# A change to a kernel

A Trainium2 kernel in raw Bass. Each change is traced through the code before it is run; then its result is given, and at the end why.

## The inputs

From the reference program:

~~~python
kernel_name = 'mk_prb_d1_jaxref_r4_c3cc49'
_drawn_inputs = setup_inputs
def setup_inputs(seed: int=0):
    np.random.seed(seed)
    _w = jnp.asarray
    def _L0_attn_setup():
        import jax, jax.numpy as jnp
        import numpy as np
        N_HEAD = 16
        N_EMBED = 512
        N_BLOCK = 512
        THETA = 10000.0
        def _rope_cos_sin(n_head, head_dim):
            freqs = THETA ** (-(jnp.arange(0, head_dim, 2, dtype=jnp.float32) / head_dim))
            t = jnp.arange(n_head, dtype=jnp.float32)
            ang = jnp.outer(t, freqs)
            return (jnp.cos(ang)[None, :, None, :], jnp.sin(ang)[None, :, None, :])
        def _apply_rope(x, cos, sin):
            B, H, T, hd = x.shape
            xp = x.reshape(B, H, T, hd // 2, 2)
            a, b = (xp[..., 0], xp[..., 1])
            out = jnp.stack([a * cos - b * sin, a * sin + b * cos], axis=-1)
            return out.reshape(B, H, T, hd)
        key = jax.random.key(seed)
        ks = jax.random.split(key, 5)
        E = N_EMBED
        x = jax.random.normal(ks[0], (2, 512, E), dtype=jnp.float32)
        s = 1.0 / np.sqrt(E)
        w_attn = jax.random.normal(ks[1], (E, 3 * E), dtype=jnp.float32) * s
        b_attn = jnp.zeros((3 * E,), dtype=jnp.float32)
        w_proj = jax.random.normal(ks[2], (E, E), dtype=jnp.float32) * s
        b_proj = jnp.zeros((E,), dtype=jnp.float32)
        return {'x': x, 'w_attn': w_attn, 'b_attn': b_attn, 'w_proj': w_proj, 'b_proj': b_proj}
    _L0_attn_in = _L0_attn_setup()
    def _L0_ffn_setup():
        import jax, jax.numpy as jnp
        import numpy as np
        TOP_K = 2
        key = jax.random.key(seed)
        k1, k2, k3, k4 = jax.random.split(key, 4)
        B, S, H, I, E = (2, 256, 512, 352, 8)
        hidden_states = jax.random.normal(k1, (B, S, H), dtype=jnp.float32)
        gate_w = jax.random.normal(k2, (E, H), dtype=jnp.float32) * (1.0 / np.sqrt(H))
        w1 = jax.random.normal(k3, (E, 2 * I, H), dtype=jnp.float32) * (1.0 / np.sqrt(H))
        w2 = jax.random.normal(k4, (E, H, I), dtype=jnp.float32) * (1.0 / np.sqrt(I))
        return {'hidden_states': hidden_states, 'gate_w': gate_w, 'w1': w1, 'w2': w2}
    _L0_ffn_in = _L0_ffn_setup()
    _d = {'L0_attn_x': _L0_attn_in['x'], 'L0_attn_w_attn': _L0_attn_in['w_attn'], 'L0_attn_b_attn': _L0_attn_in['b_attn'], 'L0_attn_w_proj': _L0_attn_in['w_proj'], 'L0_attn_b_proj': _L0_attn_in['b_proj'], 'L0_ffn_gate_w': _L0_ffn_in['gate_w'], 'L0_ffn_w1': _L0_ffn_in['w1'], 'L0_ffn_w2': _L0_ffn_in['w2']}
    _x0 = _d['L0_attn_x']
    _d['L0_attn_x'] = jax.random.normal(jax.random.fold_in(jax.random.key(seed), 1), (2, 1024, 512), dtype=_x0.dtype)
    del _x0
    return _d
def setup_inputs(seed=0):
    import zlib
    import numpy as np
    out = dict(_drawn_inputs(seed))
    spreads = {'L0_attn_b_attn': (0.0, 0.8), 'L0_attn_b_proj': (0.0, 0.1)}
    factors = {}
    for name, (base, spread) in spreads.items():
        noise = np.random.default_rng([zlib.crc32(name.encode()), seed]).standard_normal(out[name].shape)
        drawn = base * np.exp(spread * noise) if base else spread * noise
        out[name] = jnp.asarray(drawn.astype(out[name].dtype))
    for name, factor in factors.items():
        out[name] = (out[name] * factor).astype(out[name].dtype)
    return out
~~~

## The kernel

This version passes the check below. Parts that the changes do not touch are left out, as marked.

~~~python
import concourse.bass as bass
from concourse import mybir
import itertools
from contextlib import ExitStack
F32 = mybir.dt.float32
F32R = mybir.dt.float32r
BF16 = mybir.dt.bfloat16
U32 = mybir.dt.uint32
I32 = mybir.dt.int32
ALU = mybir.AluOpType
ACT = mybir.ActivationFunctionType
AX = mybir.AxisListType
P = 128
B, S, D = 2, 1024, 512
T = B * S
H, HD = 16, 32
DK = D // P
CH = 512
NCH = T // CH
TPC = CH // P
NT = T // P
E, I, TOPK = 8, 352, 2
# ... lines 23 to 28 left out
SLOT_TILES = T * TOPK // P + E - 1
XW = D + 2
PAIR = 2
VW = H // PAIR * (PAIR + 1) * HD
CLEARS = 5
CLEAR_TILES = -(-SLOT_TILES // (NCH * CLEARS)) * NCH * CLEARS
# ... lines 35 to 40 stand in the diff
    def __init__(self, nc, ctx):
        self.nc, self.ctx = nc, ctx
    def sbuf(self, name, shape, dtype):
        return self.ctx.enter_context(self.nc.sbuf_tensor(name, shape, dtype))
    def psum(self, name, shape, dtype=F32):
        return self.ctx.enter_context(self.nc.psum_tensor(name, shape, dtype))
    def sem(self, name):
        return self.ctx.enter_context(self.nc.semaphore(name))
def project_qkv(nc, keep, scratch, x, w_attn, bias_qk, bias_qk_pair, bias_v, gate_t, rope_cos, rope_sin,
                rope_cos_col, rope_sin_col):
    ctx = ExitStack()
    with ctx:
        m = Memory(nc, ctx)
        HALF = D // 2
        GATE = 2 * D + HALF
        WC = 3 * D + E
        w_lo = m.sbuf("w_lo", [P, DK, WC], F32R)
        w_hi = m.sbuf("w_hi", [P, DK, WC], F32R)
# ... lines 59 to 81 left out
        rows = keep["x_rows"]
        ident = m.sbuf("ident", [P, P], F32)
# ... lines 84 to 96 left out
        RING = 6
# ... lines 98 to 139 left out
        def _(sp):
            def load_x(c):
                sp.dma_start(rows[:, c * TPC:(c + 1) * TPC, 0:D], x_view[c]).then_inc(x_in[c], 16)
# ... lines 143 to 168 left out
        def _(pool):
# ... lines 170 to 196 left out
        def _(act):
# ... lines 198 to 213 left out
            def qk_high(i):
                lo, hi = parts[1 + i]
# ... lines 216 to 257 left out
        def _(dve):
# ... lines 259 to 287 left out
            def qk_cos(i):
                lo, hi = parts[1 + i]
# ... lines 290 to 292 left out
            def qk_sum(i, k):
                lo, hi = parts[1 + i]
# ... lines 295 to 298 left out
            def qk_low(i, k):
                lo, hi = parts[1 + i]
# ... lines 301 to 330 left out
            def choose(c):
# ... lines 332 to 349 left out
                tiles = slice(c * TPC, (c + 1) * TPC)
                V.tensor_tensor(keep["both"][:, tiles, :], mask[:, 0], mask[:, 1], ALU.add)
# ... lines 352 to 366 left out
            for a in range(TPC // 2, TPC):
                V.tensor_scalar(rows[:, a, 0:D], rows[:, a, 0:D], mean_var[:, a, 0:1], rstd[:, a:a + 1],
                                ALU.subtract, ALU.mult).then_inc(xn_done, 1)
# ... lines 370 to 375 left out
            for k in range(DK):
                dve.wait_ge(wv_hi_done, k + 1)
                V.tensor_tensor(w_lo[:, k, 2 * D:WC], w_raw[:, k, 2 * D:WC], as_f32(w_hi[:, k, 2 * D:WC]),
                                ALU.subtract).then_inc(wv_done, 1)
                turned_low(0, k)
            qk_cos(0)
            for c in range(NCH):
# ... lines 383 to 391 left out
                for i in range(QK_TILES):
# ... lines 393 to 396 left out
                    V.scalar_tensor_tensor(st_lo[:, j % STG, :], bank_of("qk", c, i)[:], bias_rot[:, i:i + 1],
                                           as_f32(st_hi[:, j % STG, :]), ALU.add, ALU.subtract).then_inc(st_ready, 1)
# ... lines 399 to 412 left out
        def _(pe):
            def claim(*use):
                at = number_of[use]
# ... lines 416 to 418 left out
                if kind == "turn":
                    pe.wait_ge(xt_done, c * DK + i + 1)
# ... lines 421 to 431 left out
            def value_terms(c, v, k):
                a, half = V_HALVES[v]
                cols = slice(GATE + E, WC) if half else slice(2 * D, GATE + E)
                out = bank_of("v", c, v)[:, 0:cols.stop - cols.start]
                hi, lo = xt_hi[c % 2][:, k, a * P:(a + 1) * P], xt_lo[c % 2][:, k, a * P:(a + 1) * P]
# ... lines 437 to 439 left out
            def values(c, group):
                for k in range(DK):
                    if c == 0:
                        pe.wait_ge(wv_done, k + 1)
                    pe.wait_ge(xt_done, c * DK + k + 1)
# ... lines 445 to 450 left out
            def queries_keys(c, i):
                claim("qk", c, i)
                out = bank_of("qk", c, i)[:]
                cols = slice(i * P, (i + 1) * P)
                for k in range(DK):
                    if c == 0 and i % NG == 0:
                        pe.wait_ge(wqk_done, i // NG * DK + k + 1)
# ... lines 458 to 463 left out
            for c in range(NCH):
# ... lines 465 to 469 left out
                        values(c, [v])
                for i in range(QK_TILES):
# ... lines 472 to 496 stand in the diff
    slots_done, owners_done = m.sem("slots_done"), m.sem("owners_done")
    def pool_part(pool):
        nc.gpsimd.iota(iota_rows[:], pattern=[[P, NT]], base=0, channel_multiplier=0,
                       allow_small_or_imprecise_dtypes=True).then_inc(consts, 1)
        nc.gpsimd.iota(iota_tile[:], pattern=[[1, SLOT_TILES]], base=0, channel_multiplier=0,
# ... lines 502 to 508 left out
    def pe_part(pe):
        pe.wait_ge(consts, 4)
        rows = both[:].rearrange("p a e -> p (a e)")
        nc.tensor.matmul(rank_ps[:, 0:NT * E], before[:], rows, start=True, stop=True).then_inc(counted, 1)
        nc.tensor.matmul(total_ps[:, 0:NT * E], ones[:], rows, start=True, stop=True).then_inc(counted, 1)
    def dve_part(dve):
# ... lines 515 to 525 left out
        at, step = 0, 1
        while step < NT:
            now, then = prefix[1 - at], prefix[at]
            link(V.tensor_tensor(now[:, NT // 2:, :], then[:, NT // 2:, :], then[:, NT // 2 - step:NT // 2 - step + NT, :], ALU.add))
            at, step = 1 - at, 2 * step
# ... lines 531 to 546 left out
        V.tensor_copy(keep["slot"][:], slot_f[:]).then_inc(slots_done, 1)
    def dve_owners(dve):
# ... lines 549 to 558 left out
        V.tensor_copy(keep["tile_expert"][:], owner[:, 1, :])
        link(V.tensor_scalar(owner[:, 0, :], owner[:, 1, :], float(RING_E), -float(RING_E), ALU.is_ge, ALU.mult))
        link(V.tensor_tensor(slot_of[:], owner[:, 1, :], owner[:, 0, :], ALU.add))
        link(V.tensor_scalar(owner[:, 0, :], owner[:, 1, :], float(2 * RING_E), -float(RING_E), ALU.is_ge, ALU.mult))
        link(V.tensor_tensor(slot_of[:], slot_of[:], owner[:, 0, :], ALU.add))
        V.tensor_copy(keep["tile_slot"][:], slot_of[:])
# ... lines 565 to 586 stand in the diff
        carrier = m.sbuf("carrier_y", [P, 2], F32)
        gu = [[m.psum(f"gu{r}{j}", [P, CH]) for j in range(2)] for r in range(2)]
        turn_ps, hid_ps = m.psum("turn_ps", [P, CH]), m.psum("hid_ps", [P, CH])
        down = [m.psum(f"down{r}", [P, CH]) for r in range(2)]
        ident_done, pool_chain = m.sem("ident3_done"), m.sem("pool_chain3")
        weights_in = [m.sem(f"weights_in{e}") for e in range(E)]
        expert_ready = m.sem("expert_ready")
        proj_full, res_done = m.sem("proj_full"), m.sem("res_done")
        rows_in = [m.sem(f"rows_in{r}") for r in range(2)]
        tag_in = [m.sem(f"tag_in{r}") for r in range(2)]
        acc_started = keep["acc_started"]
# ... lines 598 to 603 stand in the diff
        in_rows = scratch["routed"].rearrange("(a p) d -> a p d", p=P)
        acc_rows = scratch["acc"][0:T, :].rearrange("(a p) (g t) -> a p g t", p=P, t=P)
        block = ctx.enter_context(nc.Block())
        def run_tiles(engine, tile, tail=1):
            for i in range(4):
                tile(i, i % 2, i // 2)
            with engine.Fori(2, (SLOT_TILES - tail) // 2) as pairs:
# ... lines 611 to 614 left out
        def past(i, least):
            return not isinstance(i, int) or i >= least
        def early(i):
            return isinstance(i, int) and i < 2
        @block.sync
# ... lines 620 to 630 stand in the diff
                    sp.wait_ge(res_done, 3 * e)
                load_weights(e)
            for e in range(RING_E):
                announce(e)
            for e in range(RING_E, E):
                end = sp.value_load(keep["expert_end"][0:1, e - RING_E:e - RING_E + 1], min_val=1, max_val=SLOT_TILES + 1)
# ... lines 637 to 639 left out
            sp.wait_ge(added, 16 * SLOT_TILES)
            for b in range(B):
                sp.dma_start(out[b], scratch["acc"][b * S:(b + 1) * S, :]).then_inc(stored, 16)
            sp.wait_ge(stored, 16 * B)
        @block.gpsimd
        def _(pool):
            nc.gpsimd.memset(ident[:], 0.0).then_inc(pool_chain, 1)
            pool.wait_ge(pool_chain, 1)
            nc.gpsimd.affine_select(out=ident[:], in_=ident[:], compare_op=ALU.not_equal, fill=1.0, base=0,
                                    pattern=[[-1, P]], channel_multiplier=1).then_inc(ident_done, 1)
            def load_tag(i, r):
                pool.dma_start(tag[:, r:r + 1, :], in_rows[bass.ds(i, 1), :, D:XW].rearrange("a p d -> p a d")).then_inc(tag_in[r], 16)
            def tile(i, r, half):
                pool.wait_ge(y_read, i + 2)
                if past(i, 1):
                    pool.wait_ge(added, i * 16)
                if past(i, 2):
                    pool.wait_ge(carried, i - 1)
                nc.gpsimd.tensor_tensor(carrier[:, r:r + 1], ident[:, 0:1], ident[:, 0:1], ALU.mult).then_inc(carried, 1)
# ... lines 659 to 665 left out
            pool.wait_ge(added, 16 * SLOT_TILES)
        @block.scalar
        def _(act):
            def load_rows(i, r):
                act.dma_start(rows[:, r:r + 1, :], in_rows[bass.ds(i, 1), :, 0:D].rearrange("a p d -> p a d")).then_inc(rows_in[r], 16)
            def rows_to_sbuf(i, r):
# ... lines 672 to 678 stand in the diff
                if not early(i):
                    act.wait_ge(added, i * 16 - 16)
                nc.scalar.activation(y[:, r, :], down[r][:], ACT.Copy, scale=tag[:, r, 1:2]).then_inc(y_read, 1)
            def tile(i, r, half):
                if past(i, 2):
                    y_to_sbuf(i - 2, r, half - 1)
                act.wait_ge(gu_full, i * 2 + 1)
# ... lines 686 to 691 stand in the diff
                    load_rows(i + 3, 1 - r)
            act.sem_inc(y_read, 1)
# ... lines 694 to 696 left out
            nc.scalar.activation(warm[:], ident[:, 0:1], ACT.Silu).then_inc(warmed, 1)
            for a in range(LATE):
                if a == LATE - 1:
                    rows_to_sbuf(0, 0)
                    load_rows(2, 0)
                at = EARLY + a
# ... lines 703 to 708 stand in the diff
        def _(dve):
            for a in range(LATE):
                at = EARLY + a
# ... lines 712 to 733 stand in the diff
                pe.wait_ge(rows_in[r], (half + 1) * 16)
                if not (isinstance(i, int) and i == 0):
                    pe.wait_ge(turned_read, i)
# ... lines 737 to 747 stand in the diff
                if not (isinstance(i, int) and i == 0):
                    pe.wait_ge(hid_read, i)
# ... lines 750 to 763 stand in the diff
            def slot_of(i):
                return pe.value_load(keep["tile_slot"][0:1, bass.ds(i, 1)], min_val=0, max_val=RING_E - 1)
            def tile(i, r, half):
                if past(i, 2):
                    before = slot_of(i - 2)
                e, slot = expert_of(i), slot_of(i)
                if past(i, 2):
                    down_product(i - 2, r, before)
                pe.wait_ge(turned_read, i + 1)
                if past(i, 2):
                    pe.wait_ge(hidden_done, i - 1)
# ... lines 775 to 784 left out
            for a in range(LATE):
                at = EARLY + a
# ... lines 787 to 790 left out
                for g in range(NG):
                    last = nc.tensor.matmul(gu[a % 2][a // 2 % 2][:], o_t[:, g, at * P:(at + 1) * P], wp[:, g, :],
                                            start=(g == 0), stop=(g == NG - 1))
                last.then_inc(proj_full, 1)
            run_tiles(pe, tile)
# ... lines 796 to 802 stand in the diff
    TQ = S // P
    NC = S // CH
    STACK = 3 * HD + 2
    HIGH_STEP = 8
    FIRST_LOAD = 4
    SENT_PER_ROUND = 5
# ... lines 809 to 814 stand in the diff
    diagonals = [k for k, (c, j) in enumerate(steps) if j >= c * TPC]
    units = [(h, t, c) for h in range(PAIR) for t in range(TQ) for c in range(t // TPC + 1)]
    NU = len(units)
    BATCH = 2
    NB = NS // BATCH
    PER = NU // NB
    RING = 3
# ... lines 822 to 834 left out
    for slot in range(-LEAD, SLOTS):
# ... lines 836 to 841 left out
    with ctx:
# ... lines 843 to 856 left out
        ident = m.sbuf("ident2", [P, P], F32)
# ... lines 858 to 860 left out
        o_t = keep["o_t"]
        res = keep["x_rows"][:, :, 0:D]
        bp = m.sbuf("bp_early", [P, D], F32)
        scores_t = [m.psum(f"scores_t{r}", [P, CH]) for r in range(RING)]
# ... lines 865 to 870 stand in the diff
        masked = m.sem("probs_masked")
        blank, consts, minus_ones = m.sem("blank"), m.sem("consts"), m.sem("minus_ones")
# ... lines 873 to 888 left out
        acc_rows = scratch["acc"][0:T, :].rearrange("(a p) (g t) -> a p g t", p=P, t=P)
        QK_LOADS = 6
        OUTS = 2 * PAIR
        def stack_rows(name):
# ... lines 893 to 899 stand in the diff
        def span_of(n):
            i, g = set_of(n)
# ... lines 902 to 904 left out
        def last_stage_uses(span):
            last = PAIRS * (span + 1) * NC
            return [(slot, (last - 1 - slot) // STAGES + 1) for slot in range(STAGES)]
        def set_heads(n):
# ... lines 909 to 914 stand in the diff
            at, name = ((hi0, "qk_hi"), (lo, "qk_lo"), (hi1, "qk_hi"))[number]
            queue.dma_start(as_f32(stack[at * HD:(at + 1) * HD, :, :]),
                            stack_rows(name)[r, :, heads, b * S:(b + 1) * S]).then_inc(qk_in[i], 16)
        def load_v(queue, n):
            i, b, heads = set_heads(n)
            queue.dma_start(v_st[i][:].rearrange("p a h d -> p (a h d)"),
                            scratch["v"][b, heads.start // PAIR].rearrange("p a n -> p (a n)")).then_inc(v_in[i], 16)
        @block.sync
        def _(sp):
            def rows(n):
                i, _ = set_of(n)
                sp.wait_ge(row_lo_done, n + 1)
                for at, row in ((3 * HD, row_hi), (3 * HD + 1, row_lo)):
                    sp.dma_start(as_f32(q_st[i][at:at + 1, :, :].rearrange("o h (i t) -> o (h i) t", t=P)),
                                 as_f32(row[:])).then_inc(row_in, 16)
            def sort_out(n, c):
                i, g = set_of(n)
                b, pair = i // PAIRS, i % PAIRS
                slot, _ = stage_of(n, c)
                sp.wait_ge(staged, n * NC + c + 1)
                for h in range(PAIR):
                    head = pair * PAIR + h
                    sp.dma_start(scratch["totals"][span_of(n), head:head + 1, c * CH:(c + 1) * CH],
                                 stage[slot][(h + 1) * HD:(h + 1) * HD + 1, :]).then_inc(stage_out[slot], 16)
                for h in range(PAIR):
                    head = pair * PAIR + h
                    sp.dma_start(o_t[head * HD:(head + 1) * HD, g, b * S + c * CH:b * S + (c + 1) * CH],
                                 stage[slot][3 * h * HD:(3 * h + 1) * HD, :]).then_inc(stage_out[slot], 16)
            def load_totals(span):
                for slot, uses in last_stage_uses(span):
                    sp.wait_ge(stage_out[slot], 16 * OUTS * uses)
# ... lines 946 to 949 left out
            def spread_shares(span):
                sp.wait_ge(shares_out, 16 * (span + 1))
                if span:
                    sp.wait_ge(scaled, span)
# ... lines 954 to 959 stand in the diff
            rows(0)
            for n in range(ROUNDS):
                if n == BIAS_ROUND - 1:
                    sp.dma_start(bp[:], b_proj.partition_broadcast(P)).then_inc(bp_in, 16)
                if n:
                    sort_out(n - 1, NC - 1)
                if n % PAIRS == 1 and n > PAIRS:
# ... lines 967 to 977 stand in the diff
            spread_shares(SPANS - 1)
# ... lines 979 to 984 stand in the diff
            nc.gpsimd.iota(keep["x_rows"][:, :, D].bitcast(U32), pattern=[[P, NT]], base=0, channel_multiplier=1).then_inc(numbered, 1)
            pool.wait_ge(numbered, 1)
            for t in (ident, ident16, mask_m, mask_t):
                nc.gpsimd.memset(t[:], 0.0).then_inc(blank, 1)
            pool.wait_ge(blank, 4)
            for t in (ident, ident16):
# ... lines 991 to 998 left out
            for i in range(SETS):
                nc.gpsimd.memset(as_f32(k_st[i][3 * HD:STACK, :, :]), -1.0).then_inc(minus_ones, 1)
            def scatter(number):
                j, a = divmod(number, NT)
                if a == 0:
                    if j:
                        pool.wait_ge(scattered, 16 * j * NT)
                    nc.gpsimd.tensor_copy(keep["x_rows"][:, :, D + 1], keep["weight"][:, j, :]).then_inc(weighted, 1)
                    pool.wait_ge(weighted, j + 1)
                pool.indirect_dma_start(out=scratch["routed"], out_offset=bass.IndirectOffsetOnAxis(
                    ap=keep["slot"][:, j, a:a + 1], axis=0), in_=keep["x_rows"][:, a, :], in_offset=None).then_inc(scattered, 16)
# ... lines 1010 to 1016 left out
            pool.wait_ge(slots_done, 1)
            def scale_span(span):
                g, b = span // B, span % B
                part = o_t[:, g, b * S:(b + 1) * S]
                pool.wait_ge(share_rows_in, 16 * HG * (span + 1))
                for slot, uses in last_stage_uses(span):
                    pool.wait_ge(stage_out[slot], 16 * OUTS * uses)
                nc.gpsimd.tensor_tensor(part, part, share_rows[:], ALU.mult).then_inc(scaled, 1)
# ... lines 1025 to 1046 left out
            pool.wait_ge(scattered, 16 * TOPK * NT)
            pool.wait_ge(scaled, SPANS)
        @block.scalar
        def _(act):
            def row_high(n):
# ... lines 1052 to 1054 left out
                nc.scalar.copy(row_hi[:], mb[place_of["turn", n, 0] % RING][0:PAIR * TQ, 0:P]).then_inc(row_hi_done, 1)
            def stage_bank(n, c):
                slot, uses = stage_of(n, c)
                act.wait_ge(pv_done, n * NS + (c + 1) * (c + 2) // 2 * TPC)
                if uses:
                    act.wait_ge(stage_out[slot], 16 * OUTS * uses)
                nc.scalar.copy(stage[slot][:], o_acc[c][:]).then_inc(staged, 1)
            def load_piece(n, piece):
                if piece < 6:
                    load_part(act, n, piece % 2, piece // 2)
                else:
                    load_v(act, n)
# ... lines 1067 to 1073 left out
            for n in range(ROUNDS):
                if n == SETS:
                    act.dma_start(keep["w_proj"][:], w_proj.rearrange("(g p) d -> p g d", p=P)).then_inc(w_proj_in, 16)
                for k, (c, j) in enumerate(steps):
                    w = min(CH, (c + 1) * CH - j * P)
                    step = n * NS + k
                    for h in range(PAIR):
# ... lines 1081 to 1084 left out
                        nc.scalar.activation(probs[:, k % PR, h, 0:w], scores_t[e % RING][:, 0:w], ACT.Exp).then_inc(exp_done, 1)
                    if k == HIGH_STEP and n + 1 < ROUNDS:
                        row_high(n + 1)
                    if k < FIRST_LOAD and 0 <= (n - BIAS_ROUND + 1) * FIRST_LOAD + k < NT:
                        a = (n - BIAS_ROUND + 1) * FIRST_LOAD + k
                        if a == 0:
                            act.wait_ge(scattered, 16 * TOPK * NT)
                        act.dma_start(res[:, a, :], x[a // TQ, a % TQ * P:(a % TQ + 1) * P, :]).then_inc(res_in[a // 2], 16)
                    if FIRST_LOAD <= k < FIRST_LOAD + 7 and n + SETS - 1 < ROUNDS:
                        if k == FIRST_LOAD and n:
                            act.wait_ge(pv_done, n * NS)
                        load_piece(n + SETS - 1, k - FIRST_LOAD)
                    if k == 2 * BATCH - 1 and n:
# ... lines 1098 to 1103 stand in the diff
        def _(dve):
            def unit(n, u):
                h, t, c = units[u]
# ... lines 1107 to 1109 left out
                to = mx[n % 2][:, h, t:t + 1] if c == 0 else mx_far[:, h, t - TPC:t - TPC + 1]
                dve.wait_ge(m_full, n * NU + u + 1)
                if t // TPC == c:
                    nc.vector.tensor_tensor_reduce(out=masked_scores[bank][:, 0:w], in0=scores, in1=mask_m[:, CH - w:CH],
                                                   scale=1.0, scalar=NEG, op0=ALU.add, op1=ALU.max,
                                                   accum_out=to).then_inc(m_free, 1)
                else:
                    nc.vector.tensor_reduce(to, scores, AX.X, ALU.max).then_inc(m_free, 1)
# ... lines 1118 to 1121 left out
            def row_low(n):
                dve.wait_ge(row_hi_done, n + 1)
                nc.vector.tensor_tensor(row_lo[:], mb[place_of["turn", n, 0] % RING][0:PAIR * TQ, 0:P], as_f32(row_hi[:]),
                                        ALU.subtract).then_inc(row_lo_done, 1)
# ... lines 1126 to 1130 left out
            def ahead(slot):
                if unit_at(slot) is not None:
                    n, u = unit_at(slot)
                    unit(n, u)
                    if u == NU - 1:
# ... lines 1136 to 1141 stand in the diff
                ahead(slot)
            for n in range(ROUNDS):
                for u in range(NU):
# ... lines 1145 to 1150 stand in the diff
                dve.wait_ge(proj_full, a + 1)
                dve.wait_ge(biased, a + 1)
# ... lines 1153 to 1157 left out
        def _(pe):
# ... lines 1159 to 1166 left out
            def unit(n, u):
# ... lines 1168 to 1170 left out
                at = place_of["unit", n, u]
# ... lines 1172 to 1176 left out
            def turn(n):
                at = place_of["turn", n, 0]
                pe.wait_ge(mx_done, n + 1)
                claim(at)
                nc.tensor.transpose(mb[at % RING][0:PAIR * TQ, 0:P], mx[n % 2][:].rearrange("p h i -> p (h i)"), ident[:]).then_inc(turned, 1)
            def scores(n, k, h):
                c, j = steps[k]
                i, _ = set_of(n)
# ... lines 1185 to 1224 left out
            pe.wait_ge(slots_done, 1)
# ... lines 1226 to 1248 left out
                    last = nc.tensor.matmul(proj_banks[a % len(proj_banks)][:], o_t[:, g, a * P:(a + 1) * P], keep["w_proj"][:, g, :],
                                            start=(g == 0), stop=(g == NG - 1))
                last.then_inc(proj_full, 1)
def attention_and_experts(nc, x, w_attn, bias_qk, bias_qk_pair, bias_v, w_proj, b_proj, gate_t, w1_t, w2_t,
                          rope_cos, rope_sin, rope_cos_col, rope_sin_col, out):
    scratch = {
        "qk_hi": nc.dram_tensor("qk_hi", [2 * D, T], F32).ap(),
        "qk_lo": nc.dram_tensor("qk_lo", [2 * D, T], F32).ap(),
# ... lines 1257 to 1262 stand in the diff
    ctx = ExitStack()
    with ctx:
        m = Memory(nc, ctx)
        keep = {
            "o_t": m.sbuf("o_t", [P, NG, T], F32),
            "w_proj": m.sbuf("w_proj", [P, NG, D], F32),
# ... lines 1269 to 1273 left out
            "tile_slot": m.sbuf("tile_slot", [1, SLOT_TILES], I32),
            "acc_started": m.sem("acc_started"),
        }
        with ExitStack() as until_attended:
            m = Memory(nc, until_attended)
            keep["mask"] = m.sbuf("mask", [P, TOPK, NT, E], F32)
# ... lines 1280 to 1287 stand in the diff
    from concourse.bass_utils import run_bass_kernel_spmd
    half = HD // 2
# ... lines 1290 to 1315 left out
~~~

## The check

Each version is built for the chip and then run in the instruction-level simulator with its race detector on. The run must end, and the outputs must be finite and agree with the reference within bounds. A version can fail by a data race, a semaphore race, a deadlock, NaN or inf, wrong values, a read of memory that it has not written, or a refusal by the build. The simulator fills memory that was never written with NaN and refuses most reads of bytes that still belong to an earlier tile.

## Change 1, to the kernel above

~~~diff
--- before.py
+++ after.py
@@ -35,6 +35,10 @@
 EARLY = S // P
 RING_E = 3
 I_TILES = [(0, 128), (128, 128), (256, 96)]
+UP_COLS = DK * 2 * I
+W_COLS = UP_COLS + len(I_TILES) * D
+PIECES_E = DK * 2 + len(I_TILES)
+PIECES = E * PIECES_E
 def as_f32(ap):
     return ap.bitcast(F32)
 class Memory:
@@ -472,25 +476,25 @@
                     queries_keys(c, i)
                     if i == AHEAD_AT and c + 1 < NCH:
                         turn(c + 1)
-def route(nc, m, keep, count_banks):
+def route(nc, m, brief, keep, count_banks):
     rank_ps, total_ps = count_banks
     iota_rows = m.sbuf("iota_rows", [P, NT], F32)
     iota_tile = m.sbuf("iota_tile", [1, SLOT_TILES], F32)
     before = m.sbuf("before", [P, P], BF16)
     ones = m.sbuf("ones16", [P, P], BF16)
     mask, both = keep["mask"], keep["both"]
-    prefix = [m.sbuf(f"prefix{i}", [P, NT // 2 + NT, E], F32) for i in range(2)]
-    over = m.sbuf("over", [P, E, NT], F32)
-    tiles = m.sbuf("tiles", [P, E], F32)
     upto = m.sbuf("upto", [P, E], F32)
-    base = m.sbuf("base", [P, E], F32)
-    place = m.sbuf("place", [P, NT, E], F32)
-    picked = m.sbuf("picked", [P, TOPK, NT, E], F32)
-    slot_f = m.sbuf("slot_f", [P, TOPK, NT], F32)
     passed = m.sbuf("passed", [1, SLOT_TILES, E], F32)
     owner = m.sbuf("owner", [1, 2, SLOT_TILES], F32)
     ends = m.sbuf("ends", [1, E], F32)
     slot_of = m.sbuf("slot_of", [1, SLOT_TILES], F32)
+    prefix = [brief.sbuf(f"prefix{i}", [P, NT // 2 + NT, E], F32) for i in range(2)]
+    over = brief.sbuf("over", [P, E, NT], F32)
+    tiles = brief.sbuf("tiles", [P, E], F32)
+    base = brief.sbuf("base", [P, E], F32)
+    place = brief.sbuf("place", [P, NT, E], F32)
+    picked = brief.sbuf("picked", [P, TOPK, NT, E], F32)
+    slot_f = brief.sbuf("slot_f", [P, TOPK, NT], F32)
     consts, pool_chain = m.sem("consts_r"), m.sem("pool_chain_r")
     chain, counted = m.sem("chain_r"), m.sem("counted")
     owner_chain = m.sem("owner_chain")
@@ -565,22 +569,24 @@
         link(V.tensor_scalar(ends[:], upto[0:1, :], 1.0, None, ALU.add))
         V.tensor_copy(keep["expert_end"][:], ends[:]).then_inc(owners_done, 1)
     return pool_part, pe_part, dve_part, dve_owners, slots_done, owners_done
-def experts(nc, keep, scratch, x, b_proj, w1_t, w2_t, out):
+def experts(nc, keep, scratch, out):
     ctx = ExitStack()
     with ctx:
         m = Memory(nc, ctx)
         o_t, tile_expert = keep["o_t"], keep["tile_expert"]
-        w1 = m.sbuf("w1", [P, RING_E, DK, 2 * I], F32)
-        w2 = m.sbuf("w2", [P, RING_E, len(I_TILES), D], F32)
+        w_hi = m.sbuf("we_hi", [P, RING_E, W_COLS], F32R)
+        w_lo = m.sbuf("we_lo", [P, RING_E, W_COLS], F32R)
         wp = keep["w_proj"]
         ident = m.sbuf("ident3", [P, P], F32)
         LATE = NT - EARLY
         res = keep["x_rows"][:, :, 0:D]
         rows = m.sbuf("rows", [P, 2, D], F32)
-        rows_t = [m.sbuf(f"rows_t{r}", [P, D], F32) for r in range(2)]
+        rows_hi = [m.sbuf(f"rows_hi{r}", [P, D], F32R) for r in range(2)]
+        rows_lo = [m.sbuf(f"rows_lo{r}", [P, D], F32R) for r in range(2)]
         gated = m.sbuf("gated", [P, I], F32)
         hidden = [m.sbuf(f"hidden{r}", [P, I], F32) for r in range(2)]
-        hidden_t = [m.sbuf(f"hidden_t{r}", [P, len(I_TILES), P], F32) for r in range(2)]
+        hidden_hi = [m.sbuf(f"hidden_hi{r}", [P, len(I_TILES), P], F32R) for r in range(2)]
+        hidden_lo = [m.sbuf(f"hidden_lo{r}", [P, len(I_TILES), P], F32R) for r in range(2)]
         y = m.sbuf("y", [P, 2, D], F32)
         tag = m.sbuf("tag", [P, 2, XW - D], F32)
         warm = m.sbuf("warm", [P, 1], F32)
@@ -598,6 +604,7 @@
         added, stored = m.sem("added"), m.sem("stored")
         carried, warmed = m.sem("carried"), m.sem("silu_table_warmed")
         turned, turned_read = m.sem("rows_turned"), m.sem("rows_t_done")
+        rows_hi_done, hid_hi_done = m.sem("rows_hi_done"), m.sem("hid_hi_done")
         gu_full, silu_done, hidden_done = m.sem("gu_full"), m.sem("silu_done"), m.sem("hidden_done")
         hid_turned, hid_read = m.sem("hid_turned"), m.sem("hid_t_done")
         y_full, y_read = m.sem("y_full"), m.sem("y_read")
@@ -620,11 +627,12 @@
         def _(sp):
             def load_weights(e):
                 at = e % RING_E
-                sp.dma_start(w1[:, at], w1_t[e].rearrange("(k p) n -> p k n", p=P)).then_inc(weights_in[e], 16)
-                sp.dma_start(w2[:, at, 0:2, :], w2_t[e, 0:2 * P, :].rearrange("(k p) n -> p k n", p=P)).then_inc(weights_in[e], 16)
-                sp.dma_start(w2[0:I - 2 * P, at, 2, :], w2_t[e, 2 * P:I, :]).then_inc(weights_in[e], 16)
+                last = W_COLS - D
+                for tile, source in ((w_hi, scratch["w_hi"]), (w_lo, scratch["w_lo"])):
+                    sp.dma_start(as_f32(tile[:, at, 0:last]), source[e, :, 0:last]).then_inc(weights_in[e], 16)
+                    sp.dma_start(as_f32(tile[0:I - 2 * P, at, last:W_COLS]), source[e, 0:I - 2 * P, last:W_COLS]).then_inc(weights_in[e], 16)
             def announce(e):
-                sp.wait_ge(weights_in[e], 3 * 16)
+                sp.wait_ge(weights_in[e], 4 * 16)
                 sp.sem_inc(expert_ready, 1)
             for e in range(RING_E):
                 if e:
@@ -672,7 +680,13 @@
                 act.wait_ge(turned, i + 1)
                 if not early(i):
                     act.wait_ge(gu_full, 2 * (i - 1))
-                nc.scalar.copy(rows_t[r][:], turn_ps[:]).then_inc(turned_read, 1)
+                nc.scalar.copy(rows_hi[r][:], turn_ps[:]).then_inc(rows_hi_done, 1)
+            def hidden_high(i, r):
+                act.wait_ge(hid_turned, i + 1)
+                if not early(i):
+                    act.wait_ge(y_full, i - 1)
+                nc.scalar.copy(hidden_hi[r][:, 0:2, :], hid_ps[:, 0:2 * P].rearrange("p (k t) -> p k t", t=P)).then_inc(hid_hi_done, 1)
+                nc.scalar.copy(hidden_hi[r][0:I - 2 * P, 2, :], hid_ps[0:I - 2 * P, 2 * P:3 * P]).then_inc(hid_hi_done, 1)
             def y_to_sbuf(i, r, half):
                 act.wait_ge(y_full, i + 1)
                 act.wait_ge(tag_in[r], half * 16 + 16)
@@ -686,6 +700,8 @@
                 if past(i, 1):
                     act.wait_ge(hidden_done, i)
                 nc.scalar.activation(gated[:], gu[r][0][:, 0:I], ACT.Silu).then_inc(silu_done, 1)
+                if past(i, 1):
+                    hidden_high(i - 1, 1 - r)
                 if not (isinstance(i, int) and i == SLOT_TILES - 1):
                     rows_to_sbuf(i + 1, 1 - r)
                 if not (isinstance(i, int) and i + 3 >= SLOT_TILES):
@@ -703,6 +719,7 @@
                 act.wait_ge(res_done, a + 1)
                 act.dma_start(acc_rows[at], o_t[:, :, at * P:(at + 1) * P]).then_inc(acc_started, 16)
             run_tiles(act, tile, 3)
+            hidden_high(SLOT_TILES - 1, 0)
             y_to_sbuf(SLOT_TILES - 2, 1, (SLOT_TILES - 2) // 2)
             y_to_sbuf(SLOT_TILES - 1, 0, (SLOT_TILES - 1) // 2)
         @block.vector
@@ -712,22 +729,33 @@
                 dve.wait_ge(proj_full, a + 1)
                 nc.vector.tensor_tensor(o_t[:, :, at * P:(at + 1) * P], gu[a % 2][a // 2 % 2][:].rearrange("p (g t) -> p g t", t=P),
                                         res[:, at, :].rearrange("p (g t) -> p g t", t=P), ALU.add).then_inc(res_done, 1)
-            def hidden_to_sbuf(i, r):
-                dve.wait_ge(hid_turned, i + 1)
+            def rows_low(i, r):
+                dve.wait_ge(rows_hi_done, i + 1)
+                if not early(i):
+                    dve.wait_ge(gu_full, 2 * (i - 1))
+                nc.vector.tensor_tensor(rows_lo[r][:], turn_ps[:], as_f32(rows_hi[r][:]), ALU.subtract).then_inc(turned_read, 1)
+            def hidden_low(i, r):
                 if not early(i):
                     dve.wait_ge(y_full, i - 1)
-                nc.vector.tensor_copy(hidden_t[r][:, 0:2, :], hid_ps[:, 0:2 * P].rearrange("p (k t) -> p k t", t=P))
-                nc.vector.tensor_copy(hidden_t[r][0:I - 2 * P, 2, :], hid_ps[0:I - 2 * P, 2 * P:3 * P]).then_inc(hid_read, 1)
+                dve.wait_ge(hid_hi_done, 2 * i + 1)
+                nc.vector.tensor_tensor(hidden_lo[r][:, 0:2, :], hid_ps[:, 0:2 * P].rearrange("p (k t) -> p k t", t=P),
+                                        as_f32(hidden_hi[r][:, 0:2, :]), ALU.subtract)
+                dve.wait_ge(hid_hi_done, 2 * i + 2)
+                nc.vector.tensor_tensor(hidden_lo[r][0:I - 2 * P, 2, :], hid_ps[0:I - 2 * P, 2 * P:3 * P],
+                                        as_f32(hidden_hi[r][0:I - 2 * P, 2, :]), ALU.subtract).then_inc(hid_read, 1)
             def tile(i, r, half):
-                if not (isinstance(i, int) and i == 0):
-                    hidden_to_sbuf(i - 1, 1 - r)
+                if past(i, 1):
+                    hidden_low(i - 1, 1 - r)
+                if not (isinstance(i, int) and i == SLOT_TILES - 1):
+                    rows_low(i + 1, 1 - r)
                 dve.wait_ge(silu_done, i + 1)
                 dve.wait_ge(gu_full, i * 2 + 2)
                 if not early(i):
                     dve.wait_ge(hid_turned, i - 1)
                 nc.vector.tensor_tensor(hidden[r][:], gu[r][1][:, 0:I], gated[:], ALU.mult).then_inc(hidden_done, 1)
+            rows_low(0, 0)
             run_tiles(dve, tile)
-            hidden_to_sbuf(SLOT_TILES - 1, 0)
+            hidden_low(SLOT_TILES - 1, 0)
         @block.tensor
         def _(pe):
             def turn_rows(i, r, half):
@@ -737,11 +765,16 @@
                 for k in range(DK):
                     last = nc.tensor.transpose(turn_ps[:, k * P:(k + 1) * P], rows[:, r, k * P:(k + 1) * P], ident[:])
                 last.then_inc(turned, 1)
-            def up(i, r, e, j):
+            def weights(tile, slot, at, n, part=P):
+                return tile[0:part, bass.ds(slot, 1), at:at + n].rearrange("p o n -> p (o n)")
+            def up(i, r, slot, j):
+                out = gu[r][j][:, 0:I]
                 for k in range(DK):
-                    last = nc.tensor.matmul(gu[r][j][:, 0:I], rows_t[r][:, k * P:(k + 1) * P],
-                                            w1[:, bass.ds(e, 1), k, j * I:(j + 1) * I].rearrange("p o n -> p (o n)"),
-                                            start=(k == 0), stop=(k == DK - 1))
+                    hi, lo = (t[r][:, k * P:(k + 1) * P] for t in (rows_hi, rows_lo))
+                    at = (k * 2 + j) * I
+                    nc.tensor.matmul(out, hi, weights(w_hi, slot, at, I), start=(k == 0), stop=False)
+                    nc.tensor.matmul(out, hi, weights(w_lo, slot, at, I), start=False, stop=False)
+                    last = nc.tensor.matmul(out, lo, weights(w_hi, slot, at, I), start=False, stop=(k == DK - 1))
                 last.then_inc(gu_full, 1)
             def turn_hidden(i, r):
                 pe.wait_ge(hidden_done, i + 1)
@@ -750,14 +783,16 @@
                 for k, (at, n) in enumerate(I_TILES):
                     last = nc.tensor.transpose(hid_ps[0:n, k * P:(k + 1) * P], hidden[r][:, at:at + n], ident[:])
                 last.then_inc(hid_turned, 1)
-            def down_product(i, r, e):
+            def down_product(i, r, slot):
                 pe.wait_ge(hid_read, i + 1)
                 if not early(i):
                     pe.wait_ge(y_read, i)
-                for k, (at, n) in enumerate(I_TILES):
-                    last = nc.tensor.matmul(down[r][:], hidden_t[r][0:n, k, :],
-                                            w2[0:n, bass.ds(e, 1), k, :].rearrange("p o n -> p (o n)"),
-                                            start=(k == 0), stop=(k == len(I_TILES) - 1))
+                for k, (_, n) in enumerate(I_TILES):
+                    hi, lo = hidden_hi[r][0:n, k, :], hidden_lo[r][0:n, k, :]
+                    at = UP_COLS + k * D
+                    nc.tensor.matmul(down[r][:], hi, weights(w_hi, slot, at, D, n), start=(k == 0), stop=False)
+                    nc.tensor.matmul(down[r][:], hi, weights(w_lo, slot, at, D, n), start=False, stop=False)
+                    last = nc.tensor.matmul(down[r][:], lo, weights(w_hi, slot, at, D, n), start=False, stop=(k == len(I_TILES) - 1))
                 last.then_inc(y_full, 1)
             def expert_of(i):
                 return pe.value_load(tile_expert[0:1, bass.ds(i, 1)], min_val=0, max_val=E - 1)
@@ -796,7 +831,7 @@
             down_product(SLOT_TILES - 2, 1, slot_of(SLOT_TILES - 2))
             turn_hidden(SLOT_TILES - 1, 0)
             down_product(SLOT_TILES - 1, 0, slot_of(SLOT_TILES - 1))
-def attend(nc, keep, scratch, x, w_proj, b_proj):
+def attend(nc, keep, scratch, x, w_proj, b_proj, w1_t, w2_t):
     PAIRS = HG // PAIR
     SETS = B * PAIRS
     ROUNDS = NG * SETS
@@ -809,6 +844,7 @@
     BIAS_ROUND = 10
     LEAD = 36
     TURN_LAG = 2
+    HIGH_ON_DVE = 82
     LOW_LAG = 1
     steps = [(c, j) for c in range(NC) for j in range((c + 1) * TPC)]
     NS = len(steps)
@@ -865,6 +901,9 @@
         o_acc = [m.psum(f"o_acc{c}", [P, CH]) for c in range(NC)]
         mb = [m.psum(f"maxima{r}", [P, CH]) for r in range(RING)]
         proj_banks = scores_t + mb
+        piece_in = [m.sem(f"piece_in{i}") for i in range(2)]
+        piece_hi_done, piece_lo_done = m.sem("piece_hi_done"), m.sem("piece_lo_done")
+        piece_out = [m.sem(f"piece_out{i}") for i in range(2)]
         scattered = m.sem("scattered")
         w_proj_in = m.sem("w_proj_in")
         numbered, weighted = m.sem("rows_numbered"), m.sem("rows_weighted")
@@ -893,7 +932,12 @@
             return scratch[name].rearrange("(r h d) t -> r d h t", r=2, d=HD)
         totals_flat = scratch["totals"].rearrange("s h t -> s (h t)").rearrange("s (p k) -> s p k", p=P)
         shares_flat = scratch["shares"].rearrange("s h t -> s (h t)").rearrange("s (p k) -> s p k", p=P)
-        route_pool, route_pe, route_dve, route_owners, slots_done, owners_done = route(nc, m, keep, scores_t[0:2])
+        with ExitStack() as until_routed:
+            route_pool, route_pe, route_dve, route_owners, slots_done, owners_done = route(
+                nc, m, Memory(nc, until_routed), keep, scores_t[0:2])
+        w_piece = [m.sbuf(f"w_piece{i}", [P, D], F32) for i in range(2)]
+        piece_hi = [m.sbuf(f"piece_hi{i}", [P, D], F32R) for i in range(2)]
+        piece_lo = [m.sbuf(f"piece_lo{i}", [P, D], F32R) for i in range(2)]
         block = ctx.enter_context(nc.Block())
         def set_of(n):
             return n % SETS, n // SETS
@@ -909,6 +953,19 @@
             i, g = set_of(n)
             first = g * HG + i % PAIRS * PAIR
             return i, i // PAIRS, slice(first, first + PAIR)
+        def piece_of(p):
+            e, q = divmod(p, PIECES_E)
+            if q < DK * 2:
+                k, j = divmod(q, 2)
+                return e, q * I, P, I, w1_t[e, k * P:(k + 1) * P, j * I:(j + 1) * I]
+            at, rows = I_TILES[q - DK * 2]
+            return e, UP_COLS + (q - DK * 2) * D, rows, D, w2_t[e, at:at + rows, :]
+        def high_part(engine, copy, p):
+            _, _, rows, cols, _ = piece_of(p)
+            engine.wait_ge(piece_in[p % 2], 16 * (p // 2 + 1))
+            if p >= 2:
+                engine.wait_ge(piece_out[p % 2], 32 * (p // 2))
+            copy(piece_hi[p % 2][0:rows, 0:cols], w_piece[p % 2][0:rows, 0:cols]).then_inc(piece_hi_done, 1)
         def load_part(queue, n, part, number):
             i, b, heads = set_heads(n)
             stack, r, (hi0, hi1, lo) = ((q_st[i], 0, (0, 2, 1)), (k_st[i], 1, (0, 1, 2)))[part]
@@ -954,6 +1011,19 @@
                 for h in range(HG):
                     sp.dma_start(share_rows[h * HD:(h + 1) * HD, :],
                                  scratch["shares"][span, h, :].partition_broadcast(HD)).then_inc(share_rows_in, 16)
+            def load_piece(p):
+                _, _, part, cols, source = piece_of(p)
+                sp.dma_start(w_piece[p % 2][0:part, 0:cols], source).then_inc(piece_in[p % 2], 16)
+            def store_piece(n, segment):
+                p = n * NB + segment - (NB - 1)
+                if not 0 <= p < PIECES:
+                    return
+                e, at, part, cols, _ = piece_of(p)
+                sp.wait_ge(piece_lo_done, p + 1)
+                for to, tile in (("w_hi", piece_hi), ("w_lo", piece_lo)):
+                    sp.dma_start(scratch[to][e, 0:part, at:at + cols], as_f32(tile[p % 2][0:part, 0:cols])).then_inc(piece_out[p % 2], 16)
+                if p + 2 < PIECES:
+                    load_piece(p + 2)
             for n in range(SETS - 1):
                 for number in range(3):
                     load_part(sp, n, 1, number)
@@ -967,11 +1037,20 @@
                     spread_shares(n // PAIRS - 1)
                 if n % PAIRS == 0 and n:
                     load_totals(n // PAIRS - 1)
+                store_piece(n, 0)
+                store_piece(n, 1)
                 sort_out(n, 0)
+                store_piece(n, 2)
                 if n + 1 < ROUNDS:
                     rows(n + 1)
+                if n == 0:
+                    load_piece(0)
+                    load_piece(1)
+                store_piece(n, 3)
+                store_piece(n, 4)
                 if n % PAIRS == 0 and n:
                     store_shares(n // PAIRS - 1)
+                store_piece(n, 5)
             sort_out(ROUNDS - 1, NC - 1)
             load_totals(SPANS - 1)
             store_shares(SPANS - 1)
@@ -979,6 +1058,8 @@
             for a in range(EARLY):
                 sp.wait_ge(res_done, a + 1)
                 sp.dma_start(acc_rows[a], o_t[:, :, a * P:(a + 1) * P]).then_inc(keep["acc_started"], 16)
+            for i in range(2):
+                sp.wait_ge(piece_out[i], 32 * (PIECES // 2))
         @block.gpsimd
         def _(pool):
             route_pool(pool)
@@ -1098,6 +1179,8 @@
                         stage_bank(n - 1, NC - 1)
                     if k == TPC + 2 * BATCH - 1:
                         stage_bank(n, 0)
+                    if n and k % BATCH == BATCH - 1 and (n - 1) * NB + k // BATCH < HIGH_ON_DVE:
+                        high_part(act, nc.scalar.copy, (n - 1) * NB + k // BATCH)
             stage_bank(ROUNDS - 1, NC - 1)
             act.wait_ge(w_proj_in, 16)
         @block.vector
@@ -1136,6 +1219,15 @@
                         join(n)
                 if turn_at(slot - LOW_LAG) is not None:
                     row_low(turn_at(slot - LOW_LAG))
+            def low_part(p):
+                _, _, part, cols, _ = piece_of(p)
+                if p >= HIGH_ON_DVE:
+                    high_part(dve, nc.vector.tensor_copy, p)
+                dve.wait_ge(piece_hi_done, p + 1)
+                if p >= 2:
+                    dve.wait_ge(piece_out[p % 2], 32 * (p // 2))
+                nc.vector.tensor_tensor(piece_lo[p % 2][0:part, 0:cols], w_piece[p % 2][0:part, 0:cols],
+                                        as_f32(piece_hi[p % 2][0:part, 0:cols]), ALU.subtract).then_inc(piece_lo_done, 1)
             route_dve(dve)
             dve.wait_ge(consts, 4)
             for slot in range(-LEAD, 0):
@@ -1145,6 +1237,8 @@
                     ahead(n * NU + u)
                     if u == (NB - 1) * PER - 1 and n % PAIRS == 0 and n:
                         share(n // PAIRS - 1)
+                    if u % PER == PER - 1 and 0 <= n * NB + u // PER - (NB - 1) < PIECES:
+                        low_part(n * NB + u // PER - (NB - 1))
                 if n == 1:
                     route_owners(dve)
             for a in range(EARLY):
@@ -1257,6 +1351,8 @@
         "v": nc.dram_tensor("v_all", [B, H // PAIR, P, S // P, (PAIR + 1) * HD], F32).ap(),
         "routed": nc.dram_tensor("routed", [CLEAR_TILES * P, XW], F32).ap(),
         "acc": nc.dram_tensor("acc", [T + P, D], F32).ap(),
+        "w_hi": nc.dram_tensor("w_high_all", [E, P, W_COLS], F32).ap(),
+        "w_lo": nc.dram_tensor("w_low_all", [E, P, W_COLS], F32).ap(),
         "totals": nc.dram_tensor("totals_all", [NG * B, HG, S], F32).ap(),
         "shares": nc.dram_tensor("shares_all", [NG * B, HG, S], F32).ap(),
     }
@@ -1280,8 +1376,8 @@
             keep["both"] = m.sbuf("both", [P, NT, E], BF16)
             project_qkv(nc, keep, scratch, x, w_attn, bias_qk, bias_qk_pair, bias_v, gate_t, rope_cos, rope_sin,
                         rope_cos_col, rope_sin_col)
-            attend(nc, keep, scratch, x, w_proj, b_proj)
-        experts(nc, keep, scratch, x, b_proj, w1_t, w2_t, out)
+            attend(nc, keep, scratch, x, w_proj, b_proj, w1_t, w2_t)
+        experts(nc, keep, scratch, out)
 def kernel(L0_attn_x, L0_attn_w_attn, L0_attn_b_attn, L0_attn_w_proj, L0_attn_b_proj, L0_ffn_gate_w, L0_ffn_w1, L0_ffn_w2):
     import numpy as np
     import concourse.bacc as bacc
~~~

### Trace

1. The diff in order.
- Constants: UP_COLS = 4·704 = 2816, W_COLS = 4352, PIECES_E = 11, PIECES = 88.
- `route`: seven scratch tensors move to `brief`, which closes before `w_piece`, `piece_hi` and `piece_lo` are allocated.
- `experts`: fp32 weights become F32R `w_hi`/`w_lo`, loaded from DRAM scratch by four DMAs per expert. `rows_t` and `hidden_t` split into hi (ACT) and lo (DVE). New semaphores are `rows_hi_done` and `hid_hi_done`. Each matmul of `up` and `down_product` becomes three.
- `attend`: 88 weight pieces pass through SP load, ACT or DVE high part, DVE low part, and SP store.
- Two DRAM tensors are added and two signatures change.

2. Do the brief bytes die before reuse? `route_dve(dve)` uses them at run time, after the allocator has freed them. The first writer of the reused bytes is `load_piece(0)`, issued by SP after `rows(1)`, which waits `row_lo_done` at 2. That increment comes from `row_low(1)`, later than all of `route_dve` on the FIFO VectorE. `route_owners` runs after n == 1; its printed lines use `upto`, `owner`, `ends` and `slot_of`, all kept in `m`. Lines 549 to 558 are left out. The visible lines close this.

3. Piece indices. NS = 12, NB = 6, NU = 24, PER = 4. With NG = 4, PAIRS = 2 and SETS = 4, ROUNDS = 16. DVE handles p = 6n + s − 5: p = 0 at (0, 5), p = 1 at (1, 0), p = 87 at (15, 2). ACT handles p = 6(n−1) + k//2: p = 0 at n = 1, k = 1, and p = 81 at n = 14, k = 7. `HIGH_ON_DVE` = 82 hands the rest to DVE. Each piece is made once.

4. Does piece reuse race? `load_piece(p + 2)` follows `sp.wait_ge(piece_lo_done, p + 1)`, after both readers of `w_piece`. Writers of `piece_hi` and `piece_lo` wait `piece_out[p % 2]` at 32·(p//2). For p = 2 that is 32, both stores of p = 0 complete. No later store on that semaphore can be issued earlier, because its low part needs that wait. The full count is therefore unambiguous. `piece_hi_done` changes incrementer at p = 82, after DVE waited for 82 at p = 81, so that is ordered too.

5. Can the pieces deadlock? DVE at (n, s) needs ACT one batch later; at (0, 5) it needs ACT n = 1, k = 1. `rows(1)` precedes the loads on SP, and ACT does not need SP's later stores there. For ACT p = 6(n−1)+kb, the needed store sits at SP position 6n + kb − 3. At n = 1, kb = 5 that is (1, 2), behind `sort_out(1, 0)`, whose bank ACT staged at k = 7, before kb = 5's k = 11. `store_shares` follows `store_piece(n, 4)`, and `share` runs at u = 19 before that batch's `low_part`. Whether PE issues four units before the next scores lies in lines 1226 to 1248, left out. No cycle appears in print.

6. Does every scratch byte read get written? Expert load reads columns 0 to 3839 on 128 rows and 3840 to 4351 on 96 rows. Pieces 0 to 9 of each expert cover the first, and piece 10 the second. SP ends by waiting for 32·44 on both `piece_out` semaphores, so the data has landed before `experts`. Four DMAs match `4 * 16`.

7. Space in `experts`, bytes per partition: weights 104448, `o_t` 32768, `w_proj` 8192, `x_rows` 32896, `rows` 4096, row splits 8192, `gated` and `hidden` 4224, hidden splits 6144, `y` 4096, `ident` 512. The sum is 205568, plus a few hundred bytes of small tensors, against about 212,800. More than 5 KiB remains. In `attend`, 12288 are added and about 3.8 KB are given back; that total cannot be formed.

8. Rows split. ACT copies `turn_ps` to `rows_hi[r]` and increments `rows_hi_done`. DVE waits for i + 1, subtracts, and increments `turned_read`. PE waits `turned_read` before using either half and before rewriting `turn_ps`. ACT and DVE reads of that bank are ordered. For i = 2 the reuse waits want `gu_full` at 2, so tile 0's products are over. This closes.

9. Hidden split. ACT issues two copies from the single bank `hid_ps`: columns 0 to 255 on 128 partitions, then columns 256 to 383 on partitions 0 to 95. Each increments `hid_hi_done`. DVE's first subtract follows only `dve.wait_ge(hid_hi_done, 2 * i + 1)`. For i = 0 it starts at count 1, when copy one is complete and copy two is the very next ACT instruction. For i = 20 the threshold is 41, with the same shape; for i = 38 it is 77. Is copy two ordered against DVE's first read? The wait for `2 * i + 2` stands only before the second subtract. The `y_full` wait precedes both and concerns an older tile. Nothing orders them.

10. Does it matter that both only read? `hid_ps` is [P, 512] fp32, exactly one 2 KiB bank, and both accesses cover quadrants 0 to 2. The Trainium skill's PSUM page says that any two different engines on one bank and quadrant at once raise PSUM_COLLISION. It names a ScalarE read with a VectorE read, at disjoint columns too, and says that readers get wrong data. By bytes alone the two reads would be harmless, so the outcome rests on the bank rule being enforced.

11. Remaining places. PE accumulation starts only on the first hi·hi term and stops on the last lo·hi term, in separate banks `gu` and `down`. F32R operands are both hi or lo tiles; DMA into them goes through `as_f32`, as the stacks do. Down products for the last hidden tile use 96 rows, all written. In the tail, `hidden_high(38)` waits `y_full` at 37, met by the product for tile 36. These close.

12. Weighing: piece pipeline, scratch coverage and printed space hold. The one opening is step 9: ACT's second `hid_ps` copy against DVE's first subtract, in one bank, on every tile. The forecast is a PSUM bank conflict, with real doubt because both sides are reads.

Verdict before the run: it fails with a data race (chance of passing: 45 in 100).

### Result

The version failed with a data race.

~~~text
PsumBankConflict: PSUM bank conflict (core 0): DVE READ(hid_ps) and the earlier Activation READ(hid_ps) both use PSUM bank 5, partitions 0-31, and nothing orders them: the earlier instruction is Activation instruction #751 and engine DVE is only synchronized with Activation instructions through #750.
Prior Instruction I-8359 : ACT TensorCopy out=[dt.float32r@hidden_hi0_set+256:[[384, 96], [1, 128]]] in=[dt.float32@hid_ps_set+256:[[512, 96], [1, 128]]]  update:S[hid_hi_done]++1
Current Instruction I-8549 : DVE TensorTensor wait:S[hid_hi_done]>=1 out=[dt.float32r@hidden_lo0_set:[[384, 128], [1, 256]]] in=[dt.float32@hid_ps_set:[[512, 128], [1, 256]], dt.float32@hidden_hi0_set:[[384, 128], [1, 256]]] op=AluOpType.subtract 
~~~

## Trying a fix

Steps 9 and 10 found it: Activation #751 is the second `hidden_high` copy, and DVE holds only #750, through `hid_hi_done` >= 1, while both read bank 5. The first subtract must wait for both copies; `rows_low` already waits for its only copy.

~~~diff
--- before.py
+++ after.py
@@ -738,8 +738,7 @@
                 if not early(i):
                     dve.wait_ge(y_full, i - 1)
-                dve.wait_ge(hid_hi_done, 2 * i + 1)
+                dve.wait_ge(hid_hi_done, 2 * i + 2)
                 nc.vector.tensor_tensor(hidden_lo[r][:, 0:2, :], hid_ps[:, 0:2 * P].rearrange("p (k t) -> p k t", t=P),
                                         as_f32(hidden_hi[r][:, 0:2, :]), ALU.subtract)
-                dve.wait_ge(hid_hi_done, 2 * i + 2)
                 nc.vector.tensor_tensor(hidden_lo[r][0:I - 2 * P, 2, :], hid_ps[0:I - 2 * P, 2 * P:3 * P],
                                         as_f32(hidden_hi[r][0:I - 2 * P, 2, :]), ALU.subtract).then_inc(hid_read, 1)
~~~

At 2 * i + 2 both ACT copies of tile i are complete, so neither subtract shares `hid_ps` with them. The next tile's copies follow `turn_hidden`, which likely waits for `hid_read` in the printed way. ACT issues its two copies back to back and needs nothing from DVE between them, so no new deadlock arises. Counts and space are unchanged. The remaining risk is a later fault in the tile loop that this one hid. Chance of passing: 86 in 100.

The patched version passed the check.

The run confirms that waiting for both copies before the first subtract is enough in the simulator; the patched version was not run on a chip. The patch cures the fault. It gives up one overlap, of that subtract with ACT's second copy, which the bank rule forbids anyway, and keeps the whole change. The forecast's "likely waits" needs no guess: `pe.wait_ge(hid_read, i)` is printed in `turn_hidden`.

## Why change 1 failed

The deciding rule is the Trainium skill's PSUM page: two engines on one bank and quadrant at once collide, reads against reads and disjoint columns included.

The earlier kernel had DVE alone evacuate that bank, in two `tensor_copy` lines, so no second reader took part.

A chip would be harmed when the reads overlap: that page measured PSUM_COLLISION and wrong data for ScalarE-read with VectorE-read. This kernel was not run on a chip.

The trace in hindsight. The forecast was right. Step 9 decided it by asking what stands between ACT's second copy and DVE's first subtract, and step 10 added the bank rule. The result settles step 12's "real doubt because both sides are reads".

Two miscounts in step 1 had no effect. "two signatures change" is false: of the module-level functions, `route`, `experts` and `attend` all change, which makes three. "seven scratch tensors" is eight, since the `prefix` line makes two.

Steps 2 and 5 rested partly on left-out lines, as they said. The patched version keeps the piece pipeline and passed, which supports both closings in the simulator.

To carry over. When different engines use one PSUM bank, as when its evacuation is split between ScalarE and VectorE, check that of every two accesses of one quadrant of it by different engines, reads included, one is ordered after the end of the other, whichever columns they take; a wait that covers only the operand's own half leaves the bank shared.
